# A change to a kernel

A Trainium2 kernel in raw Bass. Each change is traced through the code before it is run; then its result is given, and at the end why.

## The inputs

From the reference program:

~~~python
kernel_name = 'mk_adaln_d1_jaxref_r8_e789e4'
~~~

The reference program's inputs, by name, type and shape:

~~~text
L0_attn_hidden_states: float32 [8, 256, 256]
L0_attn_c_attn_w: float32 [256, 768]
L0_attn_c_attn_b: float32 [768]
L0_attn_c_proj_w: float32 [256, 256]
L0_attn_c_proj_b: float32 [256]
L0_attn_cam_gate: float32 [128]
L0_attn_cam_w0: float32 [1]
L0_attn_cam_w1: float32 [1]
L0_ffn_gate_weight: float32 [8, 256]
L0_ffn_gate_w: float32 [8, 176, 256]
L0_ffn_up_w: float32 [8, 176, 256]
L0_ffn_down_w: float32 [8, 256, 176]
L0_ffn_sh_gate_w: float32 [352, 256]
L0_ffn_sh_up_w: float32 [352, 256]
L0_ffn_sh_down_w: float32 [256, 352]
L0_c: float32 [8, 256]
L0_wmod: float32 [256, 1536]
~~~

## The kernel

This version passes the check below. Parts that the changes do not touch are left out, as marked.

~~~python
from contextlib import ExitStack
import numpy as np
import concourse.bass as bass
from concourse import mybir
ALU = mybir.AluOpType
ACT = mybir.ActivationFunctionType
F32 = mybir.dt.float32
F32R = mybir.dt.float32r
BF16 = mybir.dt.bfloat16
U32 = mybir.dt.uint32
I32 = mybir.dt.int32
AX = mybir.AxisListType
ds = bass.ds
P = 128
# ... lines 15 to 21 left out
def adaln_block(nc, x_in, w_qkv, b_cols, w_proj, b_proj, gate_col, cam_w0, cam_w1,
                router_t, gu_t, down_t, sh_gu_t, sh_down_t, c_t, w_mod, out):
    B, S, D = x_in.shape
    NE = router_t.shape[1]
    F = down_t.shape[1]
    FS = sh_down_t.shape[0]
    KD = D // P
    TT = S // P
    T = B * S
    NPAIR = B // 2
    NT = (2 * T + NE * (P - 1)) // P
    REGION = T + P
    ROW = D + META
# ... lines 35 to 38 left out
    with ExitStack() as ctx:
        def sb(name, shape, dt=F32):
            return ctx.enter_context(nc.sbuf_tensor(name, shape, dt))
        def hilo(name, shape):
            return sb(name + "_hi", shape, F32R), sb(name + "_lo", shape, F32R)
        def sem(name):
            return ctx.enter_context(nc.semaphore(name))
# ... lines 46 to 138 left out
        s_both_ready = sem("both_ready")
# ... lines 140 to 146 left out
        s_slots_ready = sem("slots_ready")
        s_pad_ready = sem("pad_ready")
        s_table_ready = sem("table_ready")
        s_scattered = sem("scattered")
        s_est_free = sem("est_free")
        s_est0_in = sem("est0_in")
        s_est1_in = sem("est1_in")
        s_ew_hi = sem("ew_hi")
# ... lines 155 to 162 stand in the diff
        s_silu_done = sem("silu_done")
# ... lines 164 to 169 stand in the diff
        s_tile2_in = sem("tile2_in")
        s_tile3_in = sem("tile3_in")
        s_tile0_out = sem("tile0_out")
        s_tile1_out = sem("tile1_out")
        s_tile2_out = sem("tile2_out")
        s_tile3_out = sem("tile3_out")
        s_ext_done = sem("ext_done")
        s_ex_lo = sem("ex_lo")
        s_egu_done = sem("egu_done")
        s_eat_done = sem("eat_done")
        s_ea_lo = sem("ea_lo")
        s_edn_done = sem("edn_done")
        s_ex_hi = sem("ex_hi")
        s_esilu = sem("esilu")
        s_ea_hi = sem("ea_hi")
# ... lines 185 to 198 stand in the diff
        routed_out = nc.dram_tensor("routed_out", (2 * T, D), F32, kind="Internal").ap()
        ident = sb("ident", [P, P])
        before = sb("before", [P, P], BF16)
        ones = sb("ones", [P, P], BF16)
        lower = sb("lower", [P, NE, NE])
        token_id = sb("token_id", [P, B * TT])
        eidx = sb("eidx", [P, NE])
        erow = sb("erow", [P, NE])
        step128 = sb("step128", [P, T // P])
        tidx = sb("tidx", [P, NT])
# ... lines 209 to 213 left out
        h2T = hilo("h2T", [P, KD, T])
        sacol = sb("sacol", [P, 2 * KD, B])
        h2all = sb("h2all", [P, B * TT, ROW])
        lgall = sb("lgall", [P, T])
        eps_t = sb("eps_t", [P, 2 * TT])
        minus_half = sb("minus_half", [P, 2 * TT])
        eid_f = sb("eid_f", [P, NT])
        tile_u = sb("tile_u", [1, 2, NT], I32)
        pad_u = sb("pad_u", [1, NE], I32)
        attention_weights = ctx.enter_context(ExitStack())
        def hilo_attention(name, shape):
            return tuple(attention_weights.enter_context(nc.sbuf_tensor(name + x, shape, F32R)) for x in ("_hi", "_lo"))
        wqkv = hilo_attention("wqkv", [P, KD, 3 * D])
        wproj = hilo_attention("wproj", [P, KD, D])
        psum = [ctx.enter_context(nc.psum_tensor(f"bank{i}", [P, 512], F32)) for i in range(8)]
        def parts(t, *idx):
            return t[0][idx], t[1][idx]
        def mm3(pe, out_ap, l, r, start, stop):
            pe.matmul(out_ap, l[1], r[0], start=start, stop=False)
            pe.matmul(out_ap, l[0], r[1], start=False, stop=False)
            return pe.matmul(out_ap, l[0], r[0], start=False, stop=stop)
        with ExitStack() as early:
            def tb(name, shape, dt=F32):
                return early.enter_context(nc.sbuf_tensor(name, shape, dt))
            wmod_s = tb("wmod_s", [P, KD, 6 * D])
            cT = tb("cT", [P, KD, B])
            cS = tb("cS", [P, KD, B])
            stage = tb("stage", [P, 4 * D * KD + KD * NE + KD * 2 * FS + len(FT) * D])
            modS = tb("modS", [B, 6 * D])
            mrow = tb("mrow", [B, 5, D])
            bvrep = tb("bvrep", [P, KD, B])
            gsgn = tb("gsgn", [B, 2, D])
            bprow = tb("bprow", [B, D])
# ... lines 247 to 252 left out
            with nc.Block() as block:
                @block.sync
                def _(sp):
# ... lines 256 to 269 left out
                    sp.dma_start(modrow, mrow[:].rearrange("b j d -> b (j d)")).then_inc(s_modrow_out, 16)
# ... lines 271 to 294 left out
                def _(act):
# ... lines 296 to 299 left out
                    act.dma_start(bprow[:], b_proj.partition_broadcast(B)).then_inc(s_cols_in, 16)
# ... lines 301 to 306 left out
                    act.activation(wqkv[0][:, :, 0:D], q3[:, :, 0:D], ACT.Copy).then_inc(s_whi, 1)
                    act.wait_ge(s_kscaled, 1)
                    act.activation(wqkv[0][:, :, D:3 * D], q3[:, :, D:3 * D], ACT.Copy).then_inc(s_whi, 1)
                    for src, name, dst in ((s_wproj_in, "proj", wproj), (s_wrt_in, "rt", wrt), (s_wsgu_in, "sgu", wsgu)):
                        act.wait_ge(src, 16)
                        act.activation(dst[0][:], staged(name).rearrange("p (k n) -> p k n", k=KD),
                                       ACT.Copy).then_inc(s_whi, 1)
                    act.wait_ge(s_wsd_in, 16 * len(FT))
                    d3 = staged("sd").rearrange("p (k n) -> p k n", k=len(FT))
                    for j, (f, m) in enumerate(FT):
                        act.activation(wsd[0][0:m, j, :], d3[0:m, j, :], ACT.Copy).then_inc(s_whi, 1)
                @block.vector
                def _(dve):
                    dve.wait_ge(s_cols_in, 16 * 5)
                    dve.tensor_copy(bvrep[:], cols[:, 2 * KD:3 * KD].unsqueeze(2).to_broadcast([P, KD, B])).then_inc(s_bvrep_ready, 1)
                    dve.wait_ge(s_c_exp, 1)
                    dve.tensor_scalar(cS[:], cS[:], 1.0, None, ALU.add).then_inc(s_c_chain, 1)
# ... lines 324 to 326 left out
                    dve.tensor_tensor(cS[:], cS[:], cT[:], ALU.mult).then_inc(s_silu_c, 1)
                    dve.scalar_tensor_tensor(lw[:, 2:3], lw[:, 1:2], LAYER_DEPTH, lw[:, 0:1],
                                             ALU.mult, ALU.add).then_inc(s_lw_sum, 1)
                    dve.tensor_scalar(cols[:, KD:2 * KD], cols[:, KD:2 * KD], SCALE, None, ALU.mult).then_inc(s_cols_ready, 1)
                    dve.tensor_tensor(cols[:, 3 * KD + 1:3 * KD + 2], cols[:, 3 * KD:3 * KD + 1],
                                      cols[:, 2 * KD:2 * KD + 1], ALU.mult).then_inc(s_cols_ready, 1)
                    dve.wait_ge(s_lw_exp, 1)
                    dve.tensor_scalar(lw[:, 3:4], lw[:, 3:4], 1.0, None, ALU.add).then_inc(s_c_chain, 1)
# ... lines 335 to 338 left out
                    dve.tensor_scalar(q3[:, :, D:2 * D], q3[:, :, D:2 * D], SCALE, None, ALU.mult).then_inc(s_kscaled, 1)
                    dve.wait_ge(s_whi, 1)
                    dve.tensor_tensor(wqkv[1][:, :, 0:D], q3[:, :, 0:D], wqkv[0][:, :, 0:D].bitcast(F32),
                                      ALU.subtract).then_inc(s_wlo, 1)
                    dve.wait_ge(s_kscaled, 1)
                    dve.wait_ge(s_whi, 2)
                    dve.tensor_tensor(wqkv[1][:, :, D:3 * D], q3[:, :, D:3 * D], wqkv[0][:, :, D:3 * D].bitcast(F32),
                                      ALU.subtract).then_inc(s_wlo, 1)
                    dve.wait_ge(s_mod_mm, 1)
                    for j in range(3):
                        dve.tensor_copy(modS[:, 512 * j:512 * (j + 1)], psum[j][0:B, :]).then_inc(s_mod_copied, 1)
                    dve.wait_ge(s_mod_copied, 3)
                    for n, g in enumerate((2, 5)):
                        src = modS[:, g * D:(g + 1) * D]
                        dve.tensor_scalar(gsgn[:, n, :], src, 0.0, 2.0, ALU.is_ge, ALU.mult).then_inc(s_guard, 1)
                        dve.scalar_tensor_tensor(mrow[:, 4 * n, :], src, -1.0, src, ALU.mult, ALU.max).then_inc(s_guard, 1)
# ... lines 355 to 358 left out
                    for n in range(2):
                        dve.scalar_tensor_tensor(mrow[:, 4 * n, :], gsgn[:, n, :], 1.0, mrow[:, 4 * n, :],
                                                 ALU.subtract, ALU.mult).then_inc(s_guard, 1)
                    dve.tensor_scalar(mrow[:, 2, :], modS[:, 4 * D:5 * D], 1.0, None, ALU.add).then_inc(s_guard, 1)
# ... lines 363 to 365 left out
                    dve.tensor_tensor(bprow[:], bprow[:], psum[4][0:B, 0:D], ALU.add).then_inc(s_bp_ready, 1)
                    dve.wait_ge(s_bp_ready, 1)
                    dve.tensor_tensor(mrow[:, 1, :], mrow[:, 0, :], bprow[:], ALU.mult).then_inc(s_mrow_ready, 1)
# ... lines 369 to 371 left out
                    dve.tensor_scalar(sacol[:, KD:2 * KD, :], mt[:, KD:2 * KD, :], 1.0, None, ALU.add).then_inc(s_sacol_ready, 1)
                    for n, (name, dst) in enumerate((("proj", wproj), ("rt", wrt), ("sgu", wsgu))):
                        dve.wait_ge(s_whi, 3 + n)
                        dve.tensor_tensor(dst[1][:], staged(name).rearrange("p (k n) -> p k n", k=KD),
                                          dst[0][:].bitcast(F32), ALU.subtract).then_inc(s_wlo, 1)
                    d3 = staged("sd").rearrange("p (k n) -> p k n", k=len(FT))
                    for j, (f, m) in enumerate(FT):
                        dve.wait_ge(s_whi, 6 + j)
                        dve.tensor_tensor(wsd[1][0:m, j, :], d3[0:m, j, :], wsd[0][0:m, j, :].bitcast(F32),
                                          ALU.subtract).then_inc(s_wlo, 1)
# ... lines 382 to 401 left out
        with ExitStack() as attention:
            def tb(name, shape, dt=F32):
                return attention.enter_context(nc.sbuf_tensor(name, shape, dt))
# ... lines 405 to 533 left out
            def act_copy(act, ready, b, dst, src, done):
                act.wait_ge(ready, b + 1)
                act.activation(dst, src, ACT.Copy).then_inc(done, 1)
# ... lines 537 to 553 left out
            def act_ctx(act, b, u):
                act.wait_ge(s_c2_done, b + 1)
                act.activation(PT[u][0][:], bank(CO[u]), ACT.Copy).then_inc(s_ctx_hi, 1)
# ... lines 557 to 564 left out
            def dve_lo(dve, ready, b, src, hi, lo, done):
                dve.wait_ge(ready, b + 1)
                dve.tensor_tensor(lo, src, hi.bitcast(F32), ALU.subtract).then_inc(done, 1)
            def dve_h(dve, b, u):
# ... lines 569 to 571 left out
                dve.tensor_tensor(hT[u][1][:], ht[u][:], hT[u][0][:].bitcast(F32), ALU.subtract).then_inc(s_h_lo, 1)
# ... lines 573 to 581 left out
            def dve_qp(dve, b, u):
                dve.wait_ge(s_tanh_done, b + 1)
                dve.wait_ge(s_qf_ready, b + 1)
                dve.scalar_tensor_tensor(qf[u][:], th[u][:], lw[:, 3:4], qf[u][:], ALU.mult, ALU.add).then_inc(s_qp_ready, 1)
# ... lines 586 to 616 left out
            def pool_xg(pool, b, u):
                pool.wait_ge((s_xr0_in, s_xr1_in)[u], 8 * (b - u + 2))
                pool.wait_ge((s_mb0_in, s_mb1_in)[u], 8 * (b - u + 2))
                pool.tensor_tensor(xr[u][:], xr[u][:], mb[u][:, 1:2, :].to_broadcast([P, TT, D]), ALU.add).then_inc(s_xg_ready, 1)
            def pool_rstd(pool, p, var, mv, rs, rstd):
                pool.wait_ge(var, p + 1)
                pool.tensor_tensor(rs[:], mv[:, :, 1], eps_t[:], ALU.add).then_inc(rstd, 1)
                pool.wait_ge(rstd, 2 * p + 1)
                pool.tensor_tensor(rs[:], rs[:], minus_half[:], ALU.pow).then_inc(rstd, 1)
            def pool_qf(pool, b, u):
                pool.wait_ge(s_qk_lo, b + 1)
                pool.tensor_tensor(qf[u][:], QT[u][0][:, 0, :].bitcast(F32), QT[u][1][:, 0, :].bitcast(F32),
                                   ALU.add).then_inc(s_qf_ready, 1)
            def pool_x1(pool, b, u):
                pool.wait_ge(s_xg_ready, b + 1)
                pool.wait_ge(s_y_ready, b + 1)
                pool.tensor_tensor(xr[u][:], xr[u][:], yb[u][:], ALU.add).then_inc(s_x1_ready, 1)
            def pool_h2(pool, b, u):
# ... lines 635 to 637 left out
                pool.tensor_tensor(h2[u][:], yb[u][:], mb[u][:, 2:3, :].to_broadcast([P, TT, D]), ALU.mult).then_inc(s_h2_chain, 1)
                pool.wait_ge(s_h2_chain, b + 1)
                pool.tensor_tensor(h2[u][:], h2[u][:], mb[u][:, 3:4, :].to_broadcast([P, TT, D]), ALU.add).then_inc(s_h2_ready, 1)
# ... lines 641 to 770 left out
            def sp_front(sp, p):
                for b, u in pair_of(p):
                    if not (type(p) is int and p == 0):
                        sp.wait_ge(s_xt_done, b - 1)
                    sp.dma_start(xa[u][:], x_in[ds(b, 1)].rearrange("o (t p) d -> p (o t) d", p=P)).then_inc((s_xa0_in, s_xa1_in)[u], 16)
            def sp_mid(sp, p, first):
                for b, u in pair_of(p):
                    if not first:
                        sp.wait_ge(s_h2_ready, b - 1)
                    sp.dma_start(mb[u][:], modrow[ds(b, 1), 0:4 * D].to_broadcast([P, 4 * D]).rearrange("p (j d) -> p j d", d=D)).then_inc((s_mb0_in, s_mb1_in)[u], 16)
                    if not first:
                        sp.wait_ge((s_x1_out0, s_x1_out1)[u], 8 * (b - u))
                    sp.dma_start(xr[u][:], x_in[ds(b, 1)].rearrange("o (t p) d -> p (o t) d", p=P)).then_inc((s_xr0_in, s_xr1_in)[u], 16)
            def sp_store(sp, p):
                for b, u in pair_of(p):
                    sp.wait_ge(s_x1_ready, b + 1)
                    sp.dma_start(x1_dram[ds(b, 1)].rearrange("o (t p) d -> p (o t) d", p=P), xr[u][:]).then_inc((s_x1_out0, s_x1_out1)[u], 16)
            def sp_keep(sp, p):
                for b, u in pair_of(p):
                    sp.wait_ge(s_h2_ready, b + 1)
                    sp.dma_start(h2all[:, ds(b * TT, TT), 0:D], h2[u][:]).then_inc((s_h2c0, s_h2c1)[u], 16)
            with nc.Block() as block:
                @block.sync
                def _(sp):
# ... lines 795 to 808 left out
                    for x in (s_x1_out0, s_x1_out1, s_h2c0, s_h2c1):
                        sp.wait_ge(x, 16 * NPAIR)
# ... lines 811 to 824 left out
                def _(act):
# ... lines 826 to 830 left out
                    with act.Fori(1, NPAIR - 1) as p:
                        act_turn(act, p, True, True)
                    act_turn(act, NPAIR - 1, True, False)
                    act_post(act, NPAIR - 1)
                @block.vector
                def _(dve):
# ... lines 837 to 843 left out
                    with dve.Fori(1, NPAIR - 1) as p:
                        dve_turn(dve, p, True, True)
                    dve_turn(dve, NPAIR - 1, True, False)
                    p = NPAIR - 1
# ... lines 848 to 851 left out
                def _(pe):
                    pe_front(pe, 0)
                    pe_turn(pe, 0, False, True)
                    with pe.Fori(1, NPAIR - 1) as p:
                        pe_turn(pe, p, True, True)
                    pe_turn(pe, NPAIR - 1, True, False)
                    p = NPAIR - 1
# ... lines 859 to 863 left out
        with ExitStack() as ffn:
            def tb(name, shape, dt=F32):
                return ffn.enter_context(nc.sbuf_tensor(name, shape, dt))
            def ring(name, n, shape, dt=F32):
                return [tb(f"{name}{r}", shape, dt) for r in range(n)]
            def ring_hilo(name, n, shape):
                return [(tb(f"{name}{r}_hi", shape, F32R), tb(f"{name}{r}_lo", shape, F32R)) for r in range(n)]
            W1 = KD * 2 * F
            wgu = (tb("wgu_hi", [P, KD, NE * 2 * F], F32R), tb("wgu_lo", [P, KD, NE * 2 * F], F32R))
# ... lines 873 to 886 stand in the diff
            yo = [wstage[q % 2][:, 2 * F + q // 2 * D:2 * F + (q // 2 + 1) * D] for q in range(4)]
            second = ring("second", 2, [P, 1])
            wt = ring("wt", 2, [P, 1])
            dest = ring("dest", 4, [P, 1], U32)
            NR = T // P
            NG = NE // 2
            taken = [0]
            def scratch(*shape):
                n = int(np.prod(shape))
                at = B // 2 * TT * D + taken[0]
                taken[0] += n
                flat = res[:].rearrange("p b t d -> p (b t d)")[:, at:at + n]
                names = "abc"[:len(shape)]
                return flat.rearrange(f"p ({' '.join(names)}) -> p {' '.join(names)}", **dict(zip(names, shape)))
            r_sc = scratch(NR, NE)
            r_mx = scratch(NR)
            r_gm = scratch(NR, NG)
            r_gt, r_eq = (lgall[:, i * NR * NE * NE:(i + 1) * NR * NE * NE].rearrange("p (t j i) -> p t j i", j=NE, i=NE)
                          for i in range(2))
            r_grank = scratch(NR, NG)
            r_rank = scratch(NR, NE)
            r_sel = scratch(2, NR, NE)
            r_both = scratch(NR, NE // 2).bitcast(BF16)
            r_pos = scratch(NR, NE)
            r_tmp = scratch(2, NR, NE)
            r_slot = scratch(2, NR)
            slot_u = tb("slot_u", [P, 2, NR], U32)
            r_w = scratch(2, NR)
            r_cnt = scratch(NE)
            r_last = scratch(NE)
            r_end = scratch(NE, T // P)
            r_tiles = scratch(NE)
            r_ends = scratch(NE)
            r_done = scratch(NT, NE)
            r_tab = scratch(4, NT)
            pad = h2all[:, 0, :]
# ... lines 923 to 926 left out
            def bank2(t, n=256):
                return t[:, 0:2 * n].rearrange("p (a n) -> p a n", a=2)
            GUb = [psum[0:3], psum[3:6]]
            DN = psum[6:8]
# ... lines 931 to 937 stand in the diff
                last.then_inc(s_lt_done, 1)
            def pe_rank(pe):
                pe.wait_ge(s_both_ready, 1)
                pe.matmul(RNK, before[:], r_both.rearrange("p t e -> p (t e)"), start=True, stop=False)
                for j in range(NR - 1):
                    pe.matmul(RNK[:, (j + 1) * NE:].rearrange("p (t e) -> p t e", e=NE), ones[:],
                              r_both[:, j:j + 1, :].to_broadcast([P, NR - 1 - j, NE]), start=False, stop=(j == NR - 2))
                for j in range(NR):
                    last = pe.matmul(TOT, ones[:], r_both[:, j, :], start=(j == 0), stop=(j == NR - 1))
                last.then_inc(s_rank_done, 1)
            def dve_route_scores(dve):
# ... lines 949 to 952 left out
                dve.tensor_tensor(r_sc, L, r_mx.unsqueeze(2).to_broadcast([P, NR, NE]), ALU.subtract).then_inc(s_rt_a, 1)
# ... lines 954 to 956 left out
            def dve_route_select(dve):
# ... lines 958 to 963 left out
                n = done(dve.tensor_reduce(r_mx, r_sc, AX.X, ALU.add))
# ... lines 965 to 967 left out
                n = done(dve.tensor_tensor(r_sc, r_sc, r_mx.unsqueeze(2).to_broadcast([P, NR, NE]), ALU.mult))
# ... lines 969 to 972 left out
                def rank(vals, m, out_ap):
                    a = vals[:].unsqueeze(2).to_broadcast([P, NR, m, m])
                    c = vals[:].unsqueeze(3).to_broadcast([P, NR, m, m])
# ... lines 976 to 978 left out
                    n = done(dve.tensor_tensor(r_eq[:, :, 0:m, 0:m], r_eq[:, :, 0:m, 0:m],
                                               lower[:, 0:m, 0:m].unsqueeze(1).to_broadcast([P, NR, m, m]), ALU.mult))
                    dve.wait_ge(s_rt_b, n)
                    n = done(dve.tensor_tensor(r_gt[:, :, 0:m, 0:m], r_gt[:, :, 0:m, 0:m], r_eq[:, :, 0:m, 0:m], ALU.add))
                    dve.wait_ge(s_rt_b, n)
                    n = done(dve.tensor_reduce(out_ap, r_gt[:, :, 0:m, 0:m], AX.X, ALU.add))
# ... lines 985 to 993 left out
                dve.tensor_scalar(r_both, r_rank, 2.0, None, ALU.is_lt).then_inc(s_both_ready, 1)
                dve.tensor_scalar(r_sel[:, 0], r_rank, 0.0, None, ALU.is_equal)
                dve.tensor_scalar(r_sel[:, 1], r_rank, 1.0, None, ALU.is_equal).then_inc(s_sel_ready, 1)
            def dve_route_slots(dve):
# ... lines 998 to 1016 left out
                dve.tensor_copy(r_cnt, TOT).then_inc(s_tab, 1)
# ... lines 1018 to 1025 left out
                dve.tensor_copy(slot_u[:], r_slot).then_inc(s_slots_ready, 1)
            def dve_tables(dve):
# ... lines 1028 to 1037 left out
                dve.tensor_copy(pad_u[:], r_last[0:1, :]).then_inc(s_pad_ready, 1)
# ... lines 1039 to 1042 left out
                for e in range(1, NE):
                    n = done(dve.tensor_tensor(r_ends[:, e:e + 1], r_ends[:, e - 1:e], r_tiles[:, e:e + 1], ALU.add))
                    dve.wait_ge(s_tab, n)
                n = done(dve.tensor_tensor(r_done, r_ends.unsqueeze(1).to_broadcast([P, NT, NE]),
                                           tidx[:].unsqueeze(2).to_broadcast([P, NT, NE]), ALU.is_le))
                dve.wait_ge(s_tab, n)
                n = done(dve.tensor_reduce(r_tab[:, 0, :], r_done, AX.X, ALU.add))
                dve.wait_ge(s_tab, n)
                n = done(dve.tensor_tensor(r_done, r_done, r_tiles.unsqueeze(1).to_broadcast([P, NT, NE]), ALU.mult))
                dve.wait_ge(s_tab, n)
                dve.tensor_scalar(eid_f[:], r_tab[:, 0, :], float(NE - 1), None, ALU.min)
                n = done(dve.tensor_reduce(r_tab[:, 1, :], r_done, AX.X, ALU.add))
                dve.wait_ge(s_tab, n)
                dve.tensor_tensor(r_tab[:, 1, :], tidx[:], r_tab[:, 1, :], ALU.subtract)
                dve.tensor_scalar(r_tab[:, 2, :], eid_f[:], float(REGION), None, ALU.mult)
                n = done(dve.tensor_scalar(r_tab[:, 3, :], r_tab[:, 0, :], float(NE), None, ALU.is_ge))
                dve.wait_ge(s_tab, n)
                n = done(dve.scalar_tensor_tensor(r_tab[:, 2, :], r_tab[:, 1, :], float(P), r_tab[:, 2, :], ALU.mult, ALU.add))
                dve.wait_ge(s_tab, n)
                n = done(dve.tensor_scalar(r_tab[:, 0, :], r_tab[:, 2, :], r_last[:, NE - 1:NE], -1.0, ALU.subtract, ALU.mult))
                dve.wait_ge(s_tab, n)
                n = done(dve.tensor_tensor(r_tab[:, 0, :], r_tab[:, 0, :], r_tab[:, 3, :], ALU.mult))
                dve.wait_ge(s_tab, n)
                n = done(dve.tensor_tensor(r_tab[:, 2, :], r_tab[:, 2, :], r_tab[:, 0, :], ALU.add))
# ... lines 1067 to 1069 left out
            def pool_scatter(pool):
                pool.wait_ge(s_slots_ready, 1)
                for j in range(NR):
                    for i in range(2):
                        pool.indirect_dma_start(
                            out=routed_in, out_offset=bass.IndirectOffsetOnAxis(slot_u[:, i, j:j + 1], 0),
                            in_=h2all[:, j, :], in_offset=None).then_inc(s_scattered, 16)
            def sp_weights(sp, e, r, first):
                if not first:
                    sp.wait_ge(s_est_free, e - 1)
                sp.dma_start(gu_stage(r), gu_t[:, ds(e, 1), :].rearrange("(k p) o n -> p k (o n)", p=P)).then_inc((s_est0_in, s_est1_in)[r], 16)
                sp.dma_start(dn_stage(r), down_t[ds(e, 1)].rearrange("o (j p) n -> p (o j) n", p=FH)).then_inc((s_est0_in, s_est1_in)[r], 16)
            def act_weights(act, e, r):
                act.wait_ge((s_est0_in, s_est1_in)[r], 16 * (e - r) + 32)
                act.activation(wgu[0][:, :, ds(e * (2 * F), 2 * F)], gu_stage(r), ACT.Copy)
                act.activation(wdn[0][:, :, ds(e * D, D)], dn_stage(r), ACT.Copy).then_inc(s_ew_hi, 1)
            def dve_weights(dve, e, r):
                dve.wait_ge(s_ew_hi, e + 1)
                dve.tensor_tensor(wgu[1][:, :, ds(e * (2 * F), 2 * F)], gu_stage(r),
                                  wgu[0][:, :, ds(e * (2 * F), 2 * F)].bitcast(F32), ALU.subtract)
                dve.tensor_tensor(wdn[1][:, :, ds(e * D, D)], dn_stage(r),
                                  wdn[0][:, :, ds(e * D, D)].bitcast(F32), ALU.subtract).then_inc(s_est_free, 1)
            def sp_shared(sp, b, u, first):
# ... lines 1093 to 1099 stand in the diff
                for j, (f, m) in enumerate(FT):
                    for g in range(2):
                        for k in range(KD):
                            last = mm3(pe, GUb[u][j][0:m, g * S:(g + 1) * S],
                                       parts(wsgu, slice(None), k, slice(g * FS + f, g * FS + f + m)),
                                       parts(h2T, slice(None), k, ds(b * S, S)), k == 0, k == KD - 1)
# ... lines 1106 to 1108 left out
            def act_shared(act, b, u):
                def hi(j):
                    f, m = FT[j]
                    act.wait_ge(s_act_mul, b * len(FT) + j + 1)
                    act.activation(aT[u][0][0:m, j, :], aact[SJ(u, j)][0:m, :], ACT.Copy).then_inc(s_a_hi, 1)
                for j, (f, m) in enumerate(FT):
                    n = b * len(FT) + j
                    act.wait_ge(s_shgu_done, n + 1)
                    if not (type(n) is int and n < 2):
                        act.wait_ge(s_act_mul, n - 1)
                    act.activation(sact[SJ(u, j)][0:m, :], GUb[u][j][0:m, 0:S], ACT.Silu).then_inc(s_silu_done, 1)
                    if j:
                        hi(j - 1)
                hi(len(FT) - 1)
            def dve_shared(dve, b, u):
                def lo(j):
                    f, m = FT[j]
                    dve.wait_ge(s_a_hi, b * len(FT) + j + 1)
                    dve.tensor_tensor(aT[u][1][0:m, j, :], aact[SJ(u, j)][0:m, :], aT[u][0][0:m, j, :].bitcast(F32),
                                      ALU.subtract).then_inc(s_a_lo, 1)
                for j, (f, m) in enumerate(FT):
                    n = b * len(FT) + j
                    q = SJ(u, j)
                    dve.wait_ge(s_silu_done, n + 1)
                    if not (type(n) is int and n < 2):
                        dve.wait_ge(s_a_lo, n - 1)
                    dve.tensor_tensor(aact[q][0:m, :], sact[q][0:m, :], GUb[u][j][0:m, S:2 * S], ALU.mult).then_inc(s_act_mul, 1)
                    if j:
                        lo(j - 1)
                lo(len(FT) - 1)
            def pe_shared_down(pe, b, u, first):
                if not first:
                    pe.wait_ge(s_og_ready, b - 1)
                pe.wait_ge(s_a_lo, len(FT) * (b + 1))
                for t in range(TT):
                    for j, (f, m) in enumerate(FT):
                        last = mm3(pe, DN[u][:, t * D:(t + 1) * D],
                                   parts(aT[u], slice(0, m), j, slice(t * P, (t + 1) * P)),
                                   parts(wsd, slice(0, m), j), j == 0, j == len(FT) - 1)
# ... lines 1148 to 1156 stand in the diff
                sp.wait_ge(s_table_ready, 1)
                if not first:
                    sp.wait_ge(s_ea_ready, t - 3)
                row = sp.value_load(tile_u[0:1, 1, ds(t, 1)], min_val=0, max_val=NE * REGION - P)
                sp.dma_start(xt_in[r][:], routed_in[ds(row, P), :]).then_inc(tile_sems[r], 16)
# ... lines 1162 to 1165 left out
            def pe_tile_in(pe, t, r):
                pe.wait_ge(tile_sems[r], tile_wait(t, r))
                for d in range(KD):
                    last = pe.transpose(XTb[r % 2][:, d * P:(d + 1) * P], xt_in[r][:, d * P:(d + 1) * P], ident[:])
                last.then_inc(s_ext_done, 1)
            def pe_tile_up(pe, t, r):
                pe.wait_ge(s_table_ready, 1)
# ... lines 1173 to 1179 stand in the diff
                pe.wait_ge(s_ea_ready, t + 1)
                for j in range(2):
                    last = pe.transpose(ATb[r % 2][0:FH, j * P:(j + 1) * P], av[r % 2][:, j * FH:(j + 1) * FH], ident[:])
                last.then_inc(s_eat_done, 1)
            def pe_tile_down(pe, t, r):
                pe.wait_ge(s_table_ready, 1)
                e = pe.value_load(tile_u[0:1, 0, ds(t, 1)], min_val=0, max_val=NE - 1)
                pe.wait_ge(s_ea_lo, t + 1)
                for j in range(2):
                    last = mm3(pe, EDN[r % 2][:, 0:D], parts(avT[r % 2], slice(None), j),
                               parts(wdn, slice(None), j, ds(e * D, D)), j == 0, j == 1)
# ... lines 1191 to 1197 stand in the diff
            def act_tile_act(act, t, r):
                act.wait_ge(s_eat_done, t + 1)
                act.activation(avT[r % 2][0], bank2(ATb[r % 2], P)[0:FH], ACT.Copy).then_inc(s_ea_hi, 1)
            def act_tile_out(act, t, r, first):
                act.wait_ge(s_edn_done, t + 1)
                if not first:
                    act.wait_ge(out_sems[r], 4 * (t - r))
# ... lines 1205 to 1211 stand in the diff
                if not (type(t) is int and t < 4):
                    dve.wait_ge(out_sems[r], 4 * (t - r))
                dve.tensor_tensor(second[q][:], xt_in[r][:, D + 2:D + 3], eid_f[:, ds(t, 1)], ALU.not_equal).then_inc(s_esecond, 1)
                dve.wait_ge(s_esecond, t + 1)
                dve.scalar_tensor_tensor(wt[q][:], xt_in[r][:, D + 1:D + 2], second[q][:, 0:1], xt_in[r][:, D:D + 1],
                                         ALU.mult, ALU.add)
                dve.scalar_tensor_tensor(dest[r][:], second[q][:], float(T), xt_in[r][:, D + 3:D + 4],
                                         ALU.mult, ALU.add).then_inc(s_emeta, 1)
            def dve_tile_act(dve, t, r):
# ... lines 1221 to 1223 left out
                dve.scalar_tensor_tensor(av[q], sg[q], wt[q][:, 0:1], EGU[q][:, F:2 * F],
                                         ALU.mult, ALU.mult).then_inc(s_ea_ready, 1)
            def dve_tile_lo(dve, t, r):
                q = r % 2
                dve.wait_ge(s_ea_hi, t + 1)
                dve.tensor_tensor(avT[q][1], bank2(ATb[q], P)[0:FH], avT[q][0].bitcast(F32), ALU.subtract).then_inc(s_ea_lo, 1)
            def pool_tile(pool, t, r):
                pool.wait_ge(s_emeta, t + 1)
                pool.wait_ge(s_ey_ready, t + 1)
                pool.indirect_dma_start(out=routed_out, out_offset=bass.IndirectOffsetOnAxis(dest[r][:, 0:1], 0),
# ... lines 1234 to 1262 stand in the diff
                    with sp.Fori(1, (NT - 3) // 4) as i:
                        for v in range(4):
                            sp_tile(sp, 4 * i + v, v, False)
                    for t in range(NT - 3, NT):
# ... lines 1267 to 1287 stand in the diff
                    pool_scatter(pool)
                    pool.wait_ge(s_scattered, 32 * NR)
# ... lines 1290 to 1335 stand in the diff
                        if up:
# ... lines 1337 to 1368 stand in the diff
                            pe_shared_up(pe, 2 * p + 1 + u, 1 - u, False)
                            pe_shared_down(pe, 2 * p + u, u, False)
                    pe_shared_up(pe, B - 1, 1, False)
                    pe_shared_down(pe, B - 2, 0, False)
                    pe_shared_down(pe, B - 1, 1, False)
                    def one(t, r, back, up, ahead):
# ... lines 1375 to 1388 stand in the diff
def kernel(L0_attn_hidden_states, L0_attn_c_attn_w, L0_attn_c_attn_b, L0_attn_c_proj_w, L0_attn_c_proj_b,
           L0_attn_cam_gate, L0_attn_cam_w0, L0_attn_cam_w1, L0_ffn_gate_weight, L0_ffn_gate_w, L0_ffn_up_w,
           L0_ffn_down_w, L0_ffn_sh_gate_w, L0_ffn_sh_up_w, L0_ffn_sh_down_w, L0_c, L0_wmod):
    import concourse.bacc as bacc
    from concourse.bass_utils import run_bass_kernel_spmd
    def lay(a):
        return np.ascontiguousarray(a)
    gate_w, up_w = np.asarray(L0_ffn_gate_w), np.asarray(L0_ffn_up_w)
    arrays = {
        "x": lay(L0_attn_hidden_states),
        "w_qkv": lay(L0_attn_c_attn_w),
        "b_cols": lay(np.asarray(L0_attn_c_attn_b).reshape(-1, P).T),
# ... lines 1401 to 1405 left out
        "router_t": lay(np.asarray(L0_ffn_gate_weight).T),
        "gu_t": lay(np.concatenate([gate_w, up_w], axis=1).transpose(2, 0, 1)),
        "down_t": lay(np.asarray(L0_ffn_down_w).transpose(0, 2, 1)),
        "sh_gu_t": lay(np.concatenate([np.asarray(L0_ffn_sh_gate_w), np.asarray(L0_ffn_sh_up_w)], axis=0).T),
        "sh_down_t": lay(np.asarray(L0_ffn_sh_down_w).T),
        "c_t": lay(np.asarray(L0_c).T),
# ... lines 1412 to 1419 left out
~~~

## The check

Each version is built for the chip and then run in the instruction-level simulator with its race detector on. The run must end, and the outputs must be finite and agree with the reference within bounds. A version can fail by a data race, a semaphore race, a deadlock, NaN or inf, wrong values, a read of memory that it has not written, or a refusal by the build. The simulator fills memory that was never written with NaN and refuses most reads of bytes that still belong to an earlier tile.

## Change 1, to the kernel above

~~~diff
--- before.py
+++ after.py
@@ -155,8 +155,6 @@
         s_res_ready = sem("res_ready")
         s_x1b0_in = sem("x1b0_in")
         s_x1b1_in = sem("x1b1_in")
-        s_gbb0_in = sem("gbb0_in")
-        s_gbb1_in = sem("gbb1_in")
         s_act_mul = sem("act_mul")
         s_shgu_done = sem("shgu_done")
         s_a_hi = sem("a_hi")
@@ -164,6 +162,7 @@
         s_a_lo = sem("a_lo")
         s_og_ready = sem("og_ready")
         s_shdn_done = sem("shdn_done")
+        s_gb_in = sem("gb_in")
         s_ea_ready = sem("ea_ready")
         s_tile0_in = sem("tile0_in")
         s_tile1_in = sem("tile1_in")
@@ -185,14 +184,19 @@
         s_ey_ready = sem("ey_ready")
         s_esecond = sem("esecond")
         s_emeta = sem("emeta")
-        s_pad_written = sem("pad_written")
-        s_pad_out = sem("pad_out")
         s_y0_in = sem("y0_in")
         s_y1_in = sem("y1_in")
-        s_fin_ready = sem("fin_ready")
+        s_y2_in = sem("y2_in")
+        s_y3_in = sem("y3_in")
+        s_y4_in = sem("y4_in")
+        s_y5_in = sem("y5_in")
+        s_y6_in = sem("y6_in")
+        s_y7_in = sem("y7_in")
+        s_pad_out = sem("pad_out")
+        s_fin_pool = sem("fin_pool")
+        s_fin_dve = sem("fin_dve")
         s_stored = sem("stored")
-        s_fin_sum = sem("fin_sum")
-        s_fin_mul = sem("fin_mul")
+        s_pad_written = sem("pad_written")
         modrow = nc.dram_tensor("modrow", (B, 5 * D), F32, kind="Internal").ap()
         x1_dram = nc.dram_tensor("x1_dram", (B, S, D), F32, kind="Internal").ap()
         routed_in = nc.dram_tensor("routed_in", (NE * REGION, ROW), F32, kind="Internal").ap()
@@ -873,14 +877,14 @@
             wdn = (tb("wdn_hi", [FH, 2, NE * D], F32R), tb("wdn_lo", [FH, 2, NE * D], F32R))
             wstage = ring("wstage", 2, [P, W1 + 2 * D])
             res = tb("res", [P, B, TT, D])
-            gbb = ring("gbb", 2, [P, 1, D])
+            gball = lgall[:].rearrange("p (b o d) -> p b o d", b=B, o=1)
             x1b = ring("x1b", 2, [P, TT, D])
             sact = ring("sact", 2, [P, S])
             aact = ring("aact", 2, [P, S])
             aT = ring_hilo("aT", 2, [P, len(FT), S])
             og = ring("og", 2, [P, TT, D])
             xt_in = ring("xt_in", 4, [P, ROW])
-            eT = [tuple(h[:, 0, q * S:(q + 1) * S].rearrange("p (k n) -> p k n", k=KD) for h in h2T) for q in range(2)]
+            eT = [tuple(h[:, 0, q * S:(q + 1) * S].rearrange("p (k n) -> p k n", k=KD) for h in h2T) for q in range(4)]
             avT = [tuple(h[0:FH, 1, q * S:(q + 1) * S].rearrange("p (k n) -> p k n", k=2) for h in h2T) for q in range(2)]
             sg = [wstage[q][:, 0:F] for q in range(2)]
             av = [wstage[q][:, F:2 * F] for q in range(2)]
@@ -931,7 +935,7 @@
             XTb, EGU, ATb, EDN = psum[0:2], psum[2:4], psum[4:6], psum[6:8]
             LOG = psum[6][:, 0:NR * NE]
             RNK = psum[7][:, 0:NR * NE]
-            TOT = psum[6][:, 0:NE]
+            TOT = psum[7][:, NR * NE:(NR + 1) * NE]
             def pe_logits_t(pe):
                 for j in range(NR):
                     last = pe.transpose(LOG[:, j * NE:(j + 1) * NE], lgall[0:NE, j * P:(j + 1) * P], ident[0:NE, 0:NE])
@@ -1093,7 +1097,6 @@
                 if not first:
                     sp.wait_ge(s_res_ready, b - 1)
                 sp.dma_start(x1b[u][:], x1_dram[ds(b, 1)].rearrange("o (t p) d -> p (o t) d", p=P)).then_inc((s_x1b0_in, s_x1b1_in)[u], 16)
-                sp.dma_start(gbb[u][:], modrow[ds(b, 1), 4 * D:5 * D].to_broadcast([P, D]).unsqueeze(1)).then_inc((s_gbb0_in, s_gbb1_in)[u], 16)
             def pe_shared_up(pe, b, u, first):
                 if not first:
                     pe.wait_ge(s_act_mul, len(FT) * (b - 1))
@@ -1148,9 +1151,10 @@
                 last.then_inc(s_shdn_done, 1)
             def dve_shared_out(dve, b, u):
                 dve.wait_ge(s_shdn_done, b + 1)
-                dve.wait_ge((s_gbb0_in, s_gbb1_in)[u], 8 * (b - u + 2))
+                dve.wait_ge(s_gb_in, 16)
                 dve.wait_ge((s_x1b0_in, s_x1b1_in)[u], 8 * (b - u + 2))
-                dve.tensor_tensor(og[u][:], bank2(DN[u]), gbb[u][:].to_broadcast([P, TT, D]), ALU.mult).then_inc(s_og_ready, 1)
+                dve.tensor_tensor(og[u][:], bank2(DN[u]), gball[:, ds(b, 1)].rearrange("p b o d -> p (b o) d").to_broadcast([P, TT, D]),
+                                  ALU.mult).then_inc(s_og_ready, 1)
                 dve.wait_ge(s_og_ready, b + 1)
                 dve.tensor_tensor(res[:, ds(b, 1)].rearrange("p o t d -> p (o t) d"), og[u][:], x1b[u][:], ALU.add).then_inc(s_res_ready, 1)
             def sp_tile(sp, t, r, first):
@@ -1173,7 +1177,7 @@
                 e = pe.value_load(tile_u[0:1, 0, ds(t, 1)], min_val=0, max_val=NE - 1)
                 pe.wait_ge(s_ex_lo, t + 1)
                 for k in range(KD):
-                    last = mm3(pe, EGU[r % 2][:, 0:2 * F], parts(eT[r % 2], slice(None), k),
+                    last = mm3(pe, EGU[r % 2][:, 0:2 * F], parts(eT[r], slice(None), k),
                                parts(wgu, slice(None), k, ds(e * (2 * F), 2 * F)), k == 0, k == KD - 1)
                 last.then_inc(s_egu_done, 1)
             def pe_tile_act(pe, t, r):
@@ -1191,7 +1195,7 @@
                 last.then_inc(s_edn_done, 1)
             def act_tile_in(act, t, r):
                 act.wait_ge(s_ext_done, t + 1)
-                act.activation(eT[r % 2][0], bank2(XTb[r % 2], P), ACT.Copy).then_inc(s_ex_hi, 1)
+                act.activation(eT[r][0], bank2(XTb[r % 2], P), ACT.Copy).then_inc(s_ex_hi, 1)
             def act_tile_silu(act, t, r):
                 act.wait_ge(s_egu_done, t + 1)
                 act.activation(sg[r % 2], EGU[r % 2][:, 0:F], ACT.Silu).then_inc(s_esilu, 1)
@@ -1205,7 +1209,7 @@
                 act.activation(yo[r], EDN[r % 2][:, 0:D], ACT.Copy).then_inc(s_ey_ready, 1)
             def dve_tile_in(dve, t, r):
                 dve.wait_ge(s_ex_hi, t + 1)
-                dve.tensor_tensor(eT[r % 2][1], bank2(XTb[r % 2], P), eT[r % 2][0].bitcast(F32), ALU.subtract).then_inc(s_ex_lo, 1)
+                dve.tensor_tensor(eT[r][1], bank2(XTb[r % 2], P), eT[r][0].bitcast(F32), ALU.subtract).then_inc(s_ex_lo, 1)
             def dve_tile_meta(dve, t, r):
                 q = r % 2
                 dve.wait_ge(tile_sems[r], tile_wait(t, r))
@@ -1234,29 +1238,40 @@
                                         in_=yo[r], in_offset=None,
                                         bounds_check=2 * T - 1, oob_is_err=False).then_inc(out_sems[r], 16)
             def steps(eng, one):
-                for t in range(5):
-                    one(t, t % 4, t >= 1, True, True)
+                for t in range(4):
+                    one(t, t, t >= 1, True, True)
                 with eng.Fori(1, (NT - 3) // 4) as i:
                     for v in range(4):
-                        one(4 * i + 1 + v, (1 + v) % 4, True, True, True)
-                one(NT - 2, (NT - 2) % 4, True, True, False)
-                one(NT - 1, (NT - 1) % 4, True, False, False)
+                        one(4 * i + v, v, True, True, True)
+                for t in range(NT - 3, NT):
+                    one(t, t % 4, True, t < NT - 1, False)
             LASTT = NT - 1
+            y_all = (h2all[:, :, 0:D].rearrange("p (b t) d -> p b t d", t=TT),
+                     h2T[0][:].bitcast(F32).rearrange("p k (b n) -> p (k b) n", b=B // KD).rearrange("p b (t d) -> p b t d", t=TT))
+            y_sems = [s_y0_in, s_y1_in, s_y2_in, s_y3_in, s_y4_in, s_y5_in, s_y6_in, s_y7_in]
+            def on_pool(b):
+                return b % 4 == 3
+            def fin_count(b, step):
+                return 3 * sum(on_pool(c) == on_pool(b) for c in range(b)) + step
+            def final(eng, b, fin):
+                eng.wait_ge(y_sems[b], 32)
+                eng.tensor_tensor(y_all[0][:, b], y_all[0][:, b], y_all[1][:, b], ALU.add).then_inc(fin, 1)
+                eng.wait_ge(fin, fin_count(b, 1))
+                eng.tensor_tensor(y_all[0][:, b], y_all[0][:, b], gball[:, b].to_broadcast([P, TT, D]), ALU.mult).then_inc(fin, 1)
+                eng.wait_ge(fin, fin_count(b, 2))
+                eng.tensor_tensor(res[:, b], res[:, b], y_all[0][:, b], ALU.add).then_inc(fin, 1)
             with nc.Block() as block:
                 @block.sync
                 def _(sp):
                     for b in range(2):
                         sp_weights(sp, b, b, True)
                         sp_shared(sp, b, b, True)
+                    sp.wait_ge(s_both_ready, 1)
+                    sp.dma_start(gball, modrow[:, 4 * D:5 * D].unsqueeze(0).to_broadcast([P, B, D]).unsqueeze(2)).then_inc(s_gb_in, 16)
                     with sp.Fori(1, NPAIR) as p:
                         for u in range(2):
                             sp_weights(sp, 2 * p + u, u, False)
                             sp_shared(sp, 2 * p + u, u, False)
-                    sp.wait_ge(s_pad_written, 2)
-                    sp.wait_ge(s_pad_ready, 1)
-                    for e in range(NE):
-                        row = sp.value_load(pad_u[0:1, e:e + 1], min_val=0, max_val=NE * REGION - P)
-                        sp.dma_start(routed_in[ds(row, P), :], pad).then_inc(s_pad_out, 16)
                     sp.wait_ge(s_pad_out, 16 * NE)
                     for t in range(4):
                         sp_tile(sp, t, t, True)
@@ -1267,21 +1282,12 @@
                         sp_tile(sp, t, t % 4, False)
                     for r in range(4):
                         sp.wait_ge(out_sems[r], 16 * ((NT + 3 - r) // 4))
-                    def fin_in(b, u):
-                        for i in range(2):
-                            sp.dma_start((x1b, og)[i][u][:], routed_out[ds(b * S + i * T, S), :].rearrange("(t p) d -> p t d", p=P)).then_inc((s_y0_in, s_y1_in)[u], 16)
-                        sp.dma_start(gbb[u][:], modrow[ds(b, 1), 4 * D:5 * D].to_broadcast([P, D]).unsqueeze(1)).then_inc((s_y0_in, s_y1_in)[u], 16)
-                    def fin_out(b, u):
-                        sp.wait_ge(s_fin_ready, b + 1)
-                        sp.dma_start(out[ds(b, 1)].rearrange("o (t p) d -> p (o t) d", p=P), res[:, ds(b, 1)].rearrange("p o t d -> p (o t) d")).then_inc(s_stored, 16)
-                    for b in range(2):
-                        fin_in(b, b)
-                    with sp.Fori(0, NPAIR - 1) as p:
-                        for u in range(2):
-                            fin_out(2 * p + u, u)
-                            fin_in(2 * p + 2 + u, u)
-                    for u in range(2):
-                        fin_out(B - 2 + u, u)
+                    for b in range(B):
+                        sp.dma_start(y_all[0][:, b], routed_out[b * S:(b + 1) * S, :].rearrange("(t p) d -> p t d", p=P)).then_inc(y_sems[b], 16)
+                        sp.dma_start(y_all[1][:, b], routed_out[T + b * S:T + (b + 1) * S, :].rearrange("(t p) d -> p t d", p=P)).then_inc(y_sems[b], 16)
+                    for b in range(B):
+                        sp.wait_ge(s_fin_pool if on_pool(b) else s_fin_dve, fin_count(b, 3))
+                        sp.dma_start(out[b].rearrange("(t p) d -> p t d", p=P), res[:, b]).then_inc(s_stored, 16)
                     sp.wait_ge(s_stored, 16 * B)
                 @block.gpsimd
                 def _(pool):
@@ -1290,46 +1296,54 @@
                     pool.memset(pad, 0.0).then_inc(s_pad_written, 1)
                     pool.wait_ge(s_pad_written, 1)
                     pool.memset(pad[:, D + META - 1:D + META], float(SKIP)).then_inc(s_pad_written, 1)
+                    pool.wait_ge(s_pad_written, 2)
+                    pool.wait_ge(s_pad_ready, 1)
+                    for e in range(NE):
+                        row = pool.value_load(pad_u[0:1, e:e + 1], min_val=0, max_val=NE * REGION - P)
+                        pool.dma_start(routed_in[ds(row, P), :], pad).then_inc(s_pad_out, 16)
                     for t in range(NT):
                         pool_tile(pool, t, t % 4)
+                    for b in range(B):
+                        if on_pool(b):
+                            final(pool, b, s_fin_pool)
                 @block.scalar
                 def _(act):
                     act_route(act)
                     for u in range(2):
+                        act_shared(act, u, u)
                         act_weights(act, u, u)
-                        act_shared(act, u, u)
                     with act.Fori(1, NPAIR) as p:
                         for u in range(2):
+                            act_shared(act, 2 * p + u, u)
                             act_weights(act, 2 * p + u, u)
-                            act_shared(act, 2 * p + u, u)
                     def one(t, r, back, up, ahead):
                         if up:
                             act_tile_silu(act, t + 1, (r + 1) % 4)
                         if ahead:
-                            act_tile_in(act, t + 2, (r + 2) % 4)
+                            act_tile_in(act, t + 3, (r + 3) % 4)
                         act_tile_act(act, t, r)
                         if back:
                             act_tile_out(act, t - 1, (r - 1) % 4, type(t) is int and t < 5)
-                    act_tile_in(act, 0, 0)
-                    act_tile_in(act, 1, 1)
+                    for t in range(3):
+                        act_tile_in(act, t, t)
                     act_tile_silu(act, 0, 0)
                     steps(act, one)
                     act_tile_out(act, LASTT, LASTT % 4, False)
                 @block.vector
                 def _(dve):
                     dve_route_scores(dve)
+                    dve_shared(dve, 0, 0)
                     dve_route_select(dve)
                     dve_weights(dve, 0, 0)
                     dve_route_slots(dve)
-                    dve_shared(dve, 0, 0)
                     dve_tables(dve)
                     with dve.Fori(0, NPAIR - 1) as p:
                         for u in range(2):
+                            dve_shared(dve, 2 * p + 1 + u, 1 - u)
                             dve_weights(dve, 2 * p + 1 + u, 1 - u)
-                            dve_shared(dve, 2 * p + 1 + u, 1 - u)
                             dve_shared_out(dve, 2 * p + u, u)
+                    dve_shared(dve, B - 1, 1)
                     dve_weights(dve, B - 1, 1)
-                    dve_shared(dve, B - 1, 1)
                     dve_shared_out(dve, B - 2, 0)
                     dve_shared_out(dve, B - 1, 1)
                     def one(t, r, back, up, ahead):
@@ -1337,32 +1351,25 @@
                             dve_tile_meta(dve, t + 1, (r + 1) % 4)
                             dve_tile_act(dve, t + 1, (r + 1) % 4)
                         if ahead:
-                            dve_tile_in(dve, t + 2, (r + 2) % 4)
+                            dve_tile_in(dve, t + 3, (r + 3) % 4)
                         dve_tile_lo(dve, t, r)
-                    dve_tile_in(dve, 0, 0)
-                    dve_tile_in(dve, 1, 1)
+                    for t in range(3):
+                        dve_tile_in(dve, t, t)
                     dve_tile_meta(dve, 0, 0)
                     dve_tile_act(dve, 0, 0)
                     steps(dve, one)
-                    def fin(b, u):
-                        dve.wait_ge((s_y0_in, s_y1_in)[u], 24 * (b - u + 2))
-                        dve.tensor_tensor(x1b[u][:], x1b[u][:], og[u][:], ALU.add).then_inc(s_fin_sum, 1)
-                        dve.wait_ge(s_fin_sum, b + 1)
-                        dve.tensor_tensor(x1b[u][:], x1b[u][:], gbb[u][:].to_broadcast([P, TT, D]), ALU.mult).then_inc(s_fin_mul, 1)
-                        dve.wait_ge(s_fin_mul, b + 1)
-                        r_ = res[:, ds(b, 1)].rearrange("p o t d -> p (o t) d")
-                        dve.tensor_tensor(r_, r_, x1b[u][:], ALU.add).then_inc(s_fin_ready, 1)
-                    with dve.Fori(0, NPAIR) as p:
-                        for u in range(2):
-                            fin(2 * p + u, u)
+                    for b in range(B):
+                        if not on_pool(b):
+                            final(dve, b, s_fin_dve)
                 @block.tensor
                 def _(pe):
                     pe_logits_t(pe)
                     pe_shared_up(pe, 0, 0, True)
-                    pe_rank(pe)
                     pe_shared_up(pe, 1, 1, True)
                     pe_shared_down(pe, 0, 0, True)
+                    pe_rank(pe)
                     pe_shared_up(pe, 2, 0, False)
+                    pe.wait_ge(s_slots_ready, 1)
                     pe_shared_down(pe, 1, 1, True)
                     with pe.Fori(1, NPAIR - 1) as p:
                         for u in range(2):
@@ -1375,14 +1382,14 @@
                         if up:
                             pe_tile_up(pe, t + 1, (r + 1) % 4)
                         if ahead:
-                            pe_tile_in(pe, t + 2, (r + 2) % 4)
+                            pe_tile_in(pe, t + 3, (r + 3) % 4)
                         pe_tile_act(pe, t, r)
                         if back:
                             pe_tile_down(pe, t - 1, (r - 1) % 4)
                     pe.wait_ge(s_est_free, NE)
                     pe.wait_ge(s_og_ready, B)
-                    pe_tile_in(pe, 0, 0)
-                    pe_tile_in(pe, 1, 1)
+                    for t in range(3):
+                        pe_tile_in(pe, t, t)
                     pe_tile_up(pe, 0, 0)
                     steps(pe, one)
                     pe_tile_down(pe, LASTT, LASTT % 4)
~~~

### Trace

1. Hunks in order.
   - Semaphores: five go (`gbb0/1_in`, `fin_ready`, `fin_sum`, `fin_mul`). Nine come (`gb_in`, `y2_in` to `y7_in`, `fin_pool`, `fin_dve`).
   - `gbb` becomes `gball`, a view of `lgall`. `eT` grows from 2 to 4 slots in `h2T`.
   - `TOT` moves from psum[6] to psum[7], columns NR*NE onward.
   - `sp_shared` loses its gate DMA. `dve_shared_out` reads `gball` after `s_gb_in` 16.
   - `eT[r]` replaces `eT[r % 2]` in up, ACT in and DVE in.
   - `steps` is re-cut. `y_all`, `y_sems`, `on_pool`, `fin_count` and `final` are new.
   - SP gains one gate DMA after `s_both_ready`, loses the pad stores, and loads all y blocks. Pool gains the pad stores and some final blocks.
   - ACT and DVE run shared before weights, and DVE puts shared 0 before select. PE puts down 0 before rank and adds a wait on `s_slots_ready`.
   - Tile lookahead goes from t + 2 to t + 3, with three tiles in the prologue on PE, ACT and DVE.

2. Sizes. Eight `y_sems` and `bank2(..., 256)` fit B = 8, D = S = 256, TT = KD = 2, T = 2048. `r_gt` and `r_eq` fill `lgall` with 2·16·NE·NE = 2048 at NE = 8. `gball` needs B·D = 2048 floats, which is exactly `lgall`. NT = (4096 + 8·127)//128 = 39.

3. Can the gate DMA overwrite live rank data? SP waits `s_both_ready` 1, raised by the `tensor_scalar` on `r_rank`. `r_rank` comes from the rank routine, whose last printed read of `r_gt` is the reduce; the `r_eq` read is followed by `dve.wait_ge(s_rt_b, n)`. The PE transposes of `lgall` come before the scores. Slots lines 998 to 1016 are left out, and the printed lines show no later use of `r_gt`. The shapes match: [P,B,1,D] on both sides.

4. Does `TOT` in psum[7] spoil `RNK`? The RNK group ends at j == NR - 2 before TOT's start=True. The Trainium skill's PSUM page says that a first matmul clears the bank's written bits and not its data. RNK's values in columns 0 to 127 stay, and TOT uses 128 to 135. `pe_shared_down(1)` writes psum[7] only after `pe.wait_ge(s_slots_ready, 1)`, which follows `tensor_copy(r_cnt, TOT)` on DVE. Closed.

5. Does `pe_shared_down(0)` now hit LOG in psum[6] while it is being read? It waits `s_a_lo` len(FT), raised by `dve_shared(0)`, which follows `dve_route_scores` on DVE's in-order queue. The reader of `L` is in the scores routine. psum[6] no longer holds TOT, so rank does not touch down 0's result.

6. Deadlock in the new order? PE runs up 0, up 1, down 0, rank. Down 0 needs DVE shared 0, which needs ACT shared 0, which needs up 0 only. DVE then does select and weights 0; weights 0 needs `s_ew_hi` 1, which ACT raises right after shared 0. Slots needs rank. ACT shared 1 waits for DVE shared 1 after the tables, and the tables need nothing from ACT's later work. PE up 2 needs `s_act_mul` len(FT), already met. SP's `s_both_ready` wait needs none of SP's later loads. No cycle.

7. Middle trip p = 1: PE up 3 waits `s_act_mul` 2·len(FT), and down 2 waits `s_og_ready` 1. DVE p = 0 supplies shared 1, weights 1 and out 0. `aT[0]` for b = 2 is written after up 2, which PE issues after down 0.

8. `steps`: t = 0 to 3 are static, the loop i = 1 to 8 gives t = 4 to 35, and then 36, 37, 38. Tile-in runs 0, 1, 2 in the prologue and 3 to 38 through t + 3. All 39 tiles are covered once. At t = 4 `act_tile_out(3)` waits `out_sems[3]` for 4·(3 - 3) = 0, which is trivially true; `yo[3]` has no earlier tile, so nothing is lost.

9. `eT[q]` for q up to 3 covers h2T columns 0 to 1023 at k = 0. Shared matmuls read `h2T` before `pe.wait_ge(s_og_ready, B)`, and ACT writes only after `s_ext_done`. Slot reuse, tile t + 4 over tile t, comes after up(t) in PE's stream. Fine.

10. XTb reuse in the steady state. `XTb = psum[0:2]` is unchanged, so tile t + 3 writes the bank of tile t + 1. In `one(t)` PE first runs `pe_tile_up(t + 1)`, which waits `s_ex_lo` for t + 2. That means DVE has finished reading tile t + 1's bank, and ACT's copy came before it through `s_ex_hi`. At t = 0, tile 3 into psum[1] follows `s_ex_lo` 2. The loop is protected.

11. XTb in the prologue. PE now issues `for t in range(3): pe_tile_in(pe, t, t)` before `pe_tile_up(pe, 0, 0)`.
    - Tile 0 transposes into XTb[0] = psum[0] and raises `s_ext_done` to 1.
    - Tile 1 uses psum[1] and raises it to 2.
    - Tile 2 uses XTb[2 % 2] = psum[0] again.
    
    Which wait holds tile 2 back? `pe_tile_in` has one, `pe.wait_ge(tile_sems[r], tile_wait(t, r))`, for the load of `xt_in[2]`. SP issues that load with first=True, so it has no `s_ea_ready` wait, and it depends on nothing ACT or DVE does with tile 0.

12. Readers of tile 0 in psum[0]: ACT `activation(eT[0][0], bank2(XTb[0], P))` after `s_ext_done` 1, then DVE `tensor_tensor(eT[0][1], bank2(XTb[0], P), ...)` after `s_ex_hi` 1. Could an earlier PE wait cover them? PE's `s_est_free` NE and `s_og_ready` B both precede tile 0's transpose. The first PE wait on `s_ex_lo` is in `pe_tile_up(0)`, now behind tile 2. Nothing orders tile 2's write after these two reads. The removed sequence issued only tiles 0 and 1 there and put tile 2 behind `s_ex_lo` 1. The PSUM page also calls a TensorE write beside an ACT or DVE read of one bank and quadrant a collision.

13. Finish phase. SP waits all `out_sems` (10, 10, 10 and 9 tiles) before y loads into `h2all` and `h2T`; pad DMAs and scatters were waited. `fin_count` for DVE b = 4 starts at 9, and for Pool b = 7 at 3; both match their increments. Each `y_sems[b]` needs 32 from two DMAs. Pool's operands are all SBUF. Pool's read of `res[:, 7]` follows DVE's in-order tile work through the output chain. No fault.

14. Weighing: the only fault found is tile 2's transposes over psum[0] against ACT's and DVE's reads of tile 0. The missing order exists on every schedule and comes before any final value. Wrong values could follow from it, but the race detector should meet the unordered pair first. The forecast is a data race.

Verdict before the run: it fails with a data race (chance of passing: 3 in 100).

### Result

The version failed with a data race.

~~~text
PsumBankConflict: PSUM bank conflict (core 0): Activation READ(bank0) and the earlier PE WRITE(bank0) both use PSUM bank 0, partitions 0-31, and nothing orders them: the earlier instruction is PE instruction #1346 and engine Activation is only synchronized with PE instructions through #1342.
Prior Instruction I-3979 :  PE Matmult out=[dt.float32@bank0_set+128:[[512, 128], [1, 128]]] in=[dt.float32@ident_set:[[128, 128], [1, 128]], dt.float32@xt_in2_set+128:[[260, 128], [1, 128]]] start_tensor_calc=True stop_tensor_calc=True is_transpose=True tile_size=(128, 128) tile_position=(0, 0)  update:S[ext_done]++1
Current Instruction I-2890 : ACT Activation wait:S[ext_done]>=1 out=[dt.float32r@h2T_hi_set:[[4096, 128], [1, 256]]] in=[dt.float32@bank0_set:[[512, 128], [1, 256]], 0, 1, 0] func=ActivationFunctionType.Copy  update:S[ex_hi]++1
~~~

## Trying a fix

Step 11 found this fault: I-3979 is tile 2's second transpose from `xt_in2` into bank 0, PE #1346; I-2890 is ACT's read of tile 0, synchronized through #1342 by `ext_done>=1`. Tile 2 must follow `s_ex_lo` 1, which `pe_tile_up(pe, 0, 0)` already waits for.

~~~diff
--- before.py
+++ after.py
@@ -1389,7 +1389,8 @@
                     pe.wait_ge(s_est_free, NE)
                     pe.wait_ge(s_og_ready, B)
-                    for t in range(3):
-                        pe_tile_in(pe, t, t)
+                    pe_tile_in(pe, 0, 0)
+                    pe_tile_in(pe, 1, 1)
                     pe_tile_up(pe, 0, 0)
+                    pe_tile_in(pe, 2, 2)
                     steps(pe, one)
                     pe_tile_down(pe, LASTT, LASTT % 4)
~~~

Up 0 waits for `s_ex_lo` 1, raised after both reads of tile 0, so tile 2 now follows them. Up 0 needs only tile 0's copies, which ACT and DVE issue before they wait for tile 2; no cycle arises. Counts, buffers and the lookahead of three stay. The remaining risk is a later fault in the finish phase, which the failed run may not have reached; the printed waits appear to order it. Chance of passing: 88 in 100.

The patched version passed the check.

The run confirms the patch; the patched version was not run on a chip. It cures the fault, since tile 2's transposes now follow both reads of tile 0. It gives up only issuing them ahead of up 0; the lookahead of three stays. The forecast's "Up 0 needs only tile 0's copies" is false: `pe_tile_up` also waits for `s_table_ready`. That wait needs nothing from tile 2, so no cycle arises.

## Why change 1 failed

A TensorE write into a PSUM bank has to be ordered against other engines' reads of that bank in the quadrants that it writes, and after the last read of the contents that it overwrites. With `XTb` two banks deep, each reuse needs that order. Before the change `pe_tile_up(pe, 0, 0)` gave it for tile 2: it stood before the input of tile 2, and its wait was `s_ex_lo` 1.

A run on a chip could go wrong. From the code, ACT or DVE can read tile 2's data as tile 0's. The Trainium skill's page "PSUM — Partial Sum Buffer" adds that a TensorE write at the same time as such a read in one bank and quadrant raises a collision error.

The trace in hindsight. The trace's forecast before the first run was right, and steps 11 and 12 decided it. One detail of step 6 is false: ACT shared 0 does not need "up 0 only", since `act_shared` also waits on `s_act_mul` from `dve_shared`. The two alternate without a cycle, so the step's conclusion stands. Steps 3 to 5 rested partly on left-out lines of the rank, slots and scores routines. The gate DMA over `lgall`, the moved `TOT`, the new order of shared work, the loop re-cut and the finish phase all remain in the patched version, so the simulator's check raises nothing there.

To carry over. When a software pipeline's lookahead grows, count the prologue issues against every buffer ring, the PSUM banks included, and check that the first reuse of each slot is ordered after every read of its former contents. A steady loop that is protected does not protect the prologue.
